# A change to a kernel

A Trainium2 kernel in raw Bass. Each change is traced through the code before it is run; then its result is given, and at the end why.

## The inputs

From the reference program:

~~~python
kernel_name = 'mk_audio_tower_d1_tok_audfeat512_r4_9bf9b0'
~~~

The reference program's inputs, by name, type and shape:

~~~text
x: float32 [32, 256, 64]
L0_tok_kernel: float32 [9, 64, 128]
L0_tok_bias: float32 [128]
L0_attn_in_proj_w: float32 [128, 644]
L0_attn_conv_w: float32 [384, 1, 4]
L0_attn_conv_b: float32 [384]
L0_attn_dt_bias: float32 [4]
L0_attn_A_log: float32 [4]
L0_attn_D_skip: float32 [4]
L0_attn_norm_w: float32 [256]
L0_attn_out_proj_w: float32 [256, 128]
L0_ffn_ln_in_g: float32 [128]
L0_ffn_ln_in_b: float32 [128]
L0_ffn_router_w: float32 [128, 16]
L0_ffn_router_b: float32 [16]
L0_ffn_ew1: float32 [16, 128, 512]
L0_ffn_eb1: float32 [16, 512]
L0_ffn_ew2: float32 [16, 512, 128]
L0_ffn_eb2: float32 [16, 128]
L0_ffn_sw1: float32 [128, 256]
L0_ffn_sb1: float32 [256]
L0_ffn_sw2: float32 [256, 128]
L0_ffn_sb2: float32 [128]
L0_ffn_ff_ln_g: float32 [128]
L0_ffn_ff_ln_b: float32 [128]
L0_ffn_ff_w1: float32 [128, 512]
L0_ffn_ff_b1: float32 [512]
L0_ffn_ff_w2: float32 [512, 128]
L0_ffn_ff_b2: float32 [128]
~~~

## The kernel

This version passes the check below. Parts that the changes do not touch are left out, as marked.

~~~python
import concourse.bass as bass
from concourse import mybir
from collections import namedtuple
from contextlib import ExitStack
Unit = namedtuple("Unit", "u n q")
def skewed(eng, body, units, turns=2):
    def unit(i, c):
        return Unit(turns * i + c, i + c // turns, c % turns)
    body(unit(0, 0), None, None)
    body(unit(0, 1), unit(0, 0), None)
    for c in range(turns):
        body(unit(0, c + 2), unit(0, c + 1), unit(0, c))
# ... lines 13 to 30 left out
def ahead(eng, front, back, units, lead, turns=2):
    def unit(i, c):
        return Unit(turns * i + c, i + c // turns, c % turns)
    def both(i, c):
        back(unit(i, c))
# ... lines 36 to 46 left out
    for c in range(steps, units):
        back(unit(0, c))
def later(eng, counter, value):
    if not isinstance(value, int) or value > 0:
        eng.wait_ge(counter, value)
def audio_tower(nc, x2, tok_kernel, tok_bias, in_proj, conv_w, conv_b, dt_bias, A_log, D_skip, norm_w,
# ... lines 53 to 61 left out
    SEQS, LIN, CIN, TAPS = 32, 256, 64, 9
    L = LIN - TAPS + 1
    F = 128
    CH = L // 2
    UNITS = SEQS // 2
    NCH = 2 * SEQS
    UT = 2 * L
    NH, HD, NS = 4, 64, 64
    DI = NH * HD
    KC = 4
    PADL = KC - 1
# ... lines 73 to 78 left out
    T = SEQS * L
# ... lines 80 to 93 left out
    with ctx:
        def sb(name, shape, dt=fp32):
            return ctx.enter_context(nc.sbuf_tensor(name, shape, dt))
        def sem(name):
            return ctx.enter_context(nc.semaphore(name))
        ident = sb("ident", [128, 128])
        ones_col = sb("ones_col", [128, 1])
        minus_half = sb("minus_half", [128, 64])
        euler = sb("euler", [128, 16])
        eps_row = sb("eps_row", [128, 4])
        keep = sb("keep", [CH, 4 * NH])
        wait_carrier = sb("wait_carrier", [1, 1])
# ... lines 106 to 111 stand in the diff
        d_col = sb("d_col", [128, 2])
        nw = sb("nw", [128, 2])
        scale = sb("scale", [CH, NCH])
        lng = sb("lng", [128, 1])
        lnb = sb("lnb", [128, 1])
        rw = sb("rw", [128, E])
        rb = sb("rb", [CH, E])
        w_s1 = sb("w_s1", [128, DSH])
        b_s1 = sb("b_s1", [128, 2])
        w_s2 = sb("w_s2", [128, 2, F])
        b_s2 = sb("b_s2", [CH, F])
# ... lines 123 to 141 left out
        TAIL = sb("TAIL", [1, E], i32)
        st3 = sb("st3", [CH, 4, 6])
        mv3 = sb("mv3", [CH, 4, 2])
        ve3 = sb("ve3", [CH, 4])
        rs3 = sb("rs3", [CH, 4])
        ve8 = sb("ve8", [CH, 8])
        rs8 = sb("rs8", [CH, 8])
        zero_src = sb("zero_src", [128, F + 1])
        idx = [sb(f"idx{q}", [128, 16], i32) for q in range(2)]
        seen = sb("seen", [CH, E])
        seen16 = sb("seen16", [CH, E], bf16)
# ... lines 153 to 159 stand in the diff
        def take(parts, *shape):
            n = 1
            for k in shape:
                n *= k
            v = arena[0:parts, pos[0]:pos[0] + n]
            pos[0] += n
            assert pos[0] <= ARENA, pos[0]
            if len(shape) == 2:
                v = v.rearrange("p (a b) -> p a b", b=shape[1])
            if len(shape) == 3:
                v = v.rearrange("p (a b c) -> p a b c", b=shape[1], c=shape[2])
            return v
        def take_pair(name, shape):
            n = 1
            for k in shape[1:]:
                n *= k
            pair = []
            for part in ("hi", "lo"):
                pos[0] += pos[0] % 8 and 8 - pos[0] % 8
                pair.append(nc.alloc_sbuf_tensor_at(f"{name}_{part}", shape, mybir.dt.float32r,
                                                    offset=arena_at + 4 * pos[0]))
                pos[0] += n
                assert pos[0] <= ARENA, pos[0]
            return pair
        pos[0] = 0
        weights_at = 12800
        x_all = take(128, 2 * SEQS, CIN)
        x_sq = take(128, 2 * SEQS, CIN)
        sq = take(128, 2 * SEQS)
        wsq = take(CH, NCH)
        wnorm = take(CH, NCH)
        small = take(CH, NCH)
        wmix = take(CH, NCH)
# ... lines 193 to 199 stand in the diff
        assert pos[0] <= weights_at
        pos[0] = 0
        xin = [take(128, 4, 128) for _ in range(2)]
        v_t = take(CH, 4 * F)
        v_b = take(CH, 4 * F)
        hn = take(CH, 4, F)
        Z = [take(128, 2, UT) for _ in range(2)]
        XT = [take(128, 2, UT) for _ in range(2)]
        BT = [take(64, UT) for _ in range(2)]
        CT = [take(64, UT) for _ in range(2)]
        dt = [take(CH, 4 * NH) for _ in range(2)]
        dec = [take(CH, 4, NH) for _ in range(2)]
        Xd = take(CH, 4, DI)
        L0 = take(CH, NH, L)
        L1 = take(CH, NH, CH)
        M0 = take(CH, NH, L)
        M1 = take(CH, NH, CH)
        Tg = take(128, 2, UT)
        Yg = take(128, 2, UT)
        Sq = take(128, 2, UT)
# ... lines 220 to 229 left out
        rq = take(CH, 16)
        ss = take(CH, 16)
        s2 = take(CH, 16)
        pa = take(CH, 16)
        pb = take(CH, 16)
        tt = take(CH, 16)
        dA = take(CH, 16)
        ee2 = take(CH, 16)
        pos[0] = max(pos[0], weights_at)
        diag2 = take(CH, 2, L)
        tokw = take(128, 5, F)
# ... lines 241 to 250 stand in the diff
        key = take(CH, 8, E)
        oh = take(CH, 8, 2, E)
        lg2 = take(CH, 8, E)
        slot = take(CH, 8, E)
        pick = take(CH, 16, E)
        k1 = take(CH, 8)
        slot_f = take(CH, 16)
        newly = take(CH, E)
        mask = take(CH, 4 * E).bitcast(bf16)
        pos[0] = choosing_at
        cnt = take(128, E)
# ... lines 262 to 272 left out
        assert pos[0] <= ARENA
# ... lines 274 to 287 left out
        fhT = take(128, UT)
        FH = take(128, NF, UT)
# ... lines 290 to 293 left out
        psum = ctx.enter_context(nc.psum_tensor("psum", [128, 8, 512], fp32))
# ... lines 295 to 302 left out
        ld_ssm = sem("ld_ssm")
# ... lines 304 to 317 left out
        splits = [(w_in, [v[:, :] for v in w_in2]), (w_tap, [v[:, :, :] for v in w_tap2])]
        def rows(v, parts):
            return v.rearrange("(a n) -> a n", a=1).partition_broadcast(parts) if len(v.shape) == 1 else v
        with nc.Block() as block:
            @block.sync
            def _(sp):
                for n in range(XPARTS):
                    g = slice(n * NCH // XPARTS, (n + 1) * NCH // XPARTS)
                    sp.dma_start(x_all[:, g, :], x2[:, 0:CIN].rearrange("(n p) c -> p n c", p=128)[:, g, :])\
                        .then_inc(ld_x[n], 16)
                kw = tok_kernel.rearrange("k c f -> c k f")
                sp.dma_start(tokw[0:64, 0:5, :], kw[:, 0:TAPS:2, :]).then_inc(ld_tok, 16)
# ... lines 330 to 335 stand in the diff
                                 (w_out, out_proj.rearrange("(c p) f -> p c f", p=128))):
                    with nc.allow_non_contiguous_dma(reason="small vectors"):
                        sp.dma_start(dst, src).then_inc(ld_ssm, 16)
            @block.gpsimd
            def _(pool):
                nc.gpsimd.memset(zero_src[:, 0:F], 0.0)
                nc.gpsimd.memset(zero_src[:, F:F + 1].bitcast(i32), NO_ROW).then_inc(zeros_ready, 1)
                nc.gpsimd.memset(minus_half[:, :], -0.5)
                nc.gpsimd.memset(euler[:, :], EXP1)
                nc.gpsimd.memset(eps_row[:, :], EPS)
                nc.gpsimd.memset(ones_col[:, :], 1.0)
# ... lines 347 to 368 left out
                    out=ident[:, :], in_=ident[:, :], compare_op=ALU.not_equal, fill=1.0, base=0,
                    pattern=[[-1, 128]], channel_multiplier=1))
                for j in range(2):
                    for c in range(2):
                        v = band[:, 2 * j + c, :]
                        last = nc.gpsimd.affine_select(out=v, in_=v, compare_op=ALU.is_ge, fill=0.0,
                                                       base=TAPS - 1 - 128 * j + CH * c,
                                                       pattern=[[1, CH]], channel_multiplier=-1)
                last.then_inc(bands_ready, 1)
                nc.gpsimd.affine_select(out=diag2[:, :, 0:CH], in_=diag2[:, :, 0:CH],
                                        compare_op=ALU.not_equal, fill=1.0, base=0,
# ... lines 380 to 386 stand in the diff
                    last = nc.gpsimd.tensor_scalar(a_neg[:, j, :], a_neg[:, 0, :], -1.0, 0.0,
                                                   ALU.mult, ALU.add)
                last.then_inc(a_ready, 1)
            @block.scalar
            def _(act):
                for n in range(XPARTS):
                    g = slice(n * NCH // XPARTS, (n + 1) * NCH // XPARTS)
                    act.wait_ge(ld_x[n], 16)
# ... lines 395 to 401 stand in the diff
            @block.tensor
            def _(pe):
                pe.wait_ge(row_squares_ready, 1)
                pe.wait_ge(bands_ready, 1)
                pe.wait_ge(ld_tok, 48)
                sqv = sq.rearrange("p (b j) -> p j b", j=2)
                for c in range(2):
                    for j in range(2):
                        last = nc.tensor.matmul(psum[0:CH, 0, c * SEQS:(c + 1) * SEQS],
                                                band[:, 2 * j + c, :], sqv[:, j, :],
                                                start=(j == 0), stop=(j == 1))
                last.then_inc(windows_ready, 1)
            @block.vector
            def _(dve):
                nc.vector.memset(keep[:, :], 1.0)
                nc.vector.memset(seen[:, :], 0.0)
                nc.vector.memset(seen16[:, :], 0.0)
                link(dve, dve_step, nc.vector.memset(wait_carrier[:, :], 0.0))
                nc.vector.memset(keep[0:1, :].rearrange("p (b c h) -> p b c h", b=2, c=2)[:, :, 0, :], 0.0)
                for q in range(2):
                    for part in hnT2[q]:
                        nc.vector.memset(part[:, :, 0:PADL].bitcast(fp32), 0.0)
                for n in range(XPARTS):
                    g = slice(n * NCH // XPARTS, (n + 1) * NCH // XPARTS)
# ... lines 426 to 435 stand in the diff
                    nc.vector.tensor_scalar(w_out[:, c, :], w_out[:, c, :], nw[:, c:c + 1], None, ALU.mult)
                dve.wait_ge(windows_ready, 1)
                nc.vector.tensor_scalar(wsq.rearrange("p (b c) -> p c b", c=2),
                                        psum[0:CH, 0, 0:NCH].rearrange("p (c b) -> p c b", c=2),
                                        0.0, None, ALU.max).then_inc(wsq_ready, 1)
                dve.wait_ge(wnorm_ready, 1)
                nc.vector.tensor_scalar(wmix, wnorm, 1.0, None, ALU.is_lt)
                link(dve, dve_step, nc.vector.tensor_scalar(small, wnorm, TOK_EPS, None, ALU.add))
                link(dve, dve_step, nc.vector.reciprocal(wsq, small))
                link(dve, dve_step, nc.vector.tensor_scalar(small, wmix, -1.0, 1.0, ALU.mult, ALU.add))
                link(dve, dve_step, nc.vector.tensor_tensor(wsq, wsq, small, ALU.mult))
                link(dve, dve_step, nc.vector.tensor_tensor(wsq, wsq, wmix, ALU.add))
                link(dve, dve_step, nc.vector.tensor_scalar(scale[:, :], wsq, LAM, None, ALU.mult))
                for n, (full, (hi, lo)) in enumerate(splits):
                    dve.wait_ge(hi_ready, n + 1)
# ... lines 451 to 457 stand in the diff
                 "lg_ready up_psum up_used ffn_scaled down_psum moe_ready staged mask_ready ranks_psum "
                 "slots_ready idx_ready seen_ready total_psum tail_ready entry_ready entry_psum "
                 "diff_ready gate_ready wload tails_filled")
        s = {n: sem("a_" + n) for n in names.split()}
# ... lines 462 to 468 stand in the diff
        def routed(t):
            return ROUTE_AT.index(t) if t in ROUTE_AT else None
        def routed_before(t):
            return len([m for m in ROUTE_AT if m < t])
        def group_of(u):
            return [u in g for g in GROUPS].index(True)
        def rows_of(u):
            return slice(4 * F * u, 4 * F * (u + 1))
        with nc.Block() as block:
            x2t = x2.rearrange("(n p) c -> p n c", p=128)
            @block.sync
# ... lines 480 to 516 left out
            def _(pe):
                def product(o, stationary, moving, start, stop):
                    nc.tensor.matmul(o, stationary[0], moving[0], start=start, stop=False)
                    nc.tensor.matmul(o, stationary[0], moving[1], start=False, stop=False)
                    return nc.tensor.matmul(o, stationary[1], moving[0], start=False, stop=stop)
# ... lines 522 to 544 left out
                    later(pe, S.slots_ready, routed_before(t + 1))
                    for j in range(4):
                        last = nc.tensor.transpose(psum[:, 0, j * CH:(j + 1) * CH], hn[:, j, :],
                                                   ident[0:CH, 0:CH])
                    last.then_inc(S.hnT_psum, 1)
                def dt_projection(b, t):
                    pe.wait_ge(S.hnT_ready, b + 1)
                    pe.wait_ge(S.tanh_done, b + 1)
                    later(pe, S.moe_ready, t - 3)
                    for j in range(4):
                        t0 = PADL + CH * (j % 2)
                        last = product(psum[0:CH, 1, 128 * j:128 * j + 128],
# ... lines 557 to 576 stand in the diff
                    if what == "z":
                        last = product(o, [v[:, part * 128:(part + 1) * 128] for v in w_in2],
                                       [v[:, :, PADL:] for v in hnT2[b % 2]], True, True)
                    else:
                        for w in range(KC):
                            last = product(o, [v[:, w, part * 128:(part + 1) * 128] for v in w_tap2],
# ... lines 583 to 589 stand in the diff
                            col = j * DI + k * 128
                            last = nc.tensor.transpose(psum[0:CH, 5 + col // 512,
                                                            col % 512:col % 512 + 128],
                                                       XT[b % 2][:, k, j * CH:(j + 1) * CH], ident[:, :])
                    last.then_inc(S.px_ready, 1)
                def scores(c, n):
                    w = 2 * c + n
                    if n == 0:
# ... lines 598 to 604 stand in the diff
                    nc.tensor.matmul(psum[0:CH, 4, L:L + CH], BT[c % 2][:, t0 + CH:t0 + L],
                                     CT[c % 2][:, t0 + CH:t0 + L], start=True, stop=True)\
                        .then_inc(S.g_ready, 1)
                def decays(c, n):
                    w = 2 * c + n
                    if n == 0:
                        pe.wait_ge(S.xd_ready, c + 1)
                        pe.wait_ge(S.dec_ready, c + 1)
                    else:
                        pe.wait_ge(S.scan_done, w)
                    for h in range(NH):
                        for k in range(2):
                            col = (h % 2) * L + k * CH
# ... lines 618 to 620 left out
                    last.then_inc(S.pb_ready, 1)
                def mix(c, n):
# ... lines 623 to 628 left out
                    for h in range(NH):
                        p, k = (h % 2) * 64, h // 2
                        o = psum[p:p + 64, 7, k * L:(k + 1) * L]
                        nc.tensor.matmul(o, Xd[:, 2 * n, h * HD:(h + 1) * HD], M0[:, h, :],
                                         start=True, stop=False)
                        last = nc.tensor.matmul(o[:, CH:L], Xd[:, 2 * n + 1, h * HD:(h + 1) * HD],
# ... lines 635 to 659 left out
                    for j in range(4):
                        last = nc.tensor.transpose(psum[:, 0, j * CH:(j + 1) * CH],
                                                   x_st[d % NXS][0:CH, j, 0, 0:F], ident[0:CH, 0:CH])
                    last.then_inc(S.hhT_psum, 1)
                def logits(d):
                    if d == 0:
                        pe.wait_ge(ld_ffn, 16 * 15)
                    pe.wait_ge(S.hhT_ready, d + 1)
                    for j in range(4):
                        last = nc.tensor.matmul(psum[0:CH, 0, j * E:(j + 1) * E],
                                                hhT[:, j * CH:(j + 1) * CH], rw[:, :], start=True, stop=True)
# ... lines 671 to 677 stand in the diff
                        nc.tensor.matmul(psum[:, 2 + k, 0:UT], w_s1[:, k * 128:(k + 1) * 128], hhT,
                                         start=True, stop=True).then_inc(S.up_psum, 1)
                def shared_down(d, a, b):
                    if d == 0:
                        pe.wait_ge(S.ffn_scaled, 1)
                    pe.wait_ge(S.up_used, 2 * d + 2)
                    if a is not None:
                        pe.wait_ge(S.tanh_done, a + 1)
                    elif b is not None:
                        pe.wait_ge(S.dtu_ready, b + 1)
                    else:
# ... lines 689 to 700 left out
                    later(pe, S.lg_ready, GROUPS[m][-1] + 1)
                    n = 4 * len(GROUPS[m])
                    o = psum[0:CH, 0, 128:128 + n * E]
                    nc.tensor.matmul(o, tri[:, :], mask[:, 0:n * E], start=True, stop=False)
                    for g in range(1, n):
                        nc.tensor.matmul(o[:, g * E:n * E], ones_sq[:, 0:CH], mask[:, 0:(n - g) * E],
                                         start=False, stop=False)
                    nc.tensor.matmul(o.rearrange("p (g e) -> p g e", e=E),
                                     ones_sq[:, 0:CH], seen16[:, :].unsqueeze(1).broadcast_to([CH, n, E]),
                                     start=False, stop=True).then_inc(S.ranks_psum, 1)
                for t in range(STEPS):
# ... lines 712 to 729 stand in the diff
                pe.wait_ge(S.seen_ready, len(GROUPS))
                pe.wait_ge(S.lg_ready, UNITS)
                pe.wait_ge(S.moe_ready, UNITS)
                nc.tensor.matmul(psum[:, 0, 0:E], ones_sq[:, :], seen16[:, :], start=True, stop=True)\
                    .then_inc(S.total_psum, 1)
                pe.wait_ge(S.entry_ready, 1)
                for n in range(4):
                    last = nc.tensor.transpose(psum[0:1, 1, n * 128:(n + 1) * 128], entry[:, n:n + 1],
                                               ident[:, :])
                last.then_inc(S.entry_psum, 1)
            @block.scalar
            def _(act):
                def x_copy(a):
                    act.wait_ge(S.xT_psum, a + 1)
                    later(act, S.conv_done, a)
                    nc.scalar.activation(xT, psum[:, 0, :], ACT.Copy).then_inc(S.xT_ready, 1)
                def tanh(a):
                    act.wait_ge(S.conv_done, a + 1)
                    later(act, S.biased, a)
                    for j in range(4):
                        last = nc.scalar.activation(v_t[:, j * F:(j + 1) * F], psum[0:CH, 1, j * F:(j + 1) * F],
                                                    ACT.Tanh, scale=scale[:, 4 * a + j:4 * a + j + 1])
                    last.then_inc(S.tanh_done, 1)
                def relu(a):
                    act.wait_ge(S.biased, a + 1)
# ... lines 755 to 779 stand in the diff
                        later(act, S.pr_ready, c)
                    nc.scalar.activation(Sq[:, :, n * L:(n + 1) * L], Yg[:, :, n * L:(n + 1) * L],
                                         ACT.Square).then_inc(S.sq_ready, 1)
                def hhT_copy(d):
                    if d == 0:
                        act.wait_ge(ld_ffn, 16 * 15)
                    act.wait_ge(S.hhT_psum, d + 1)
                    nc.scalar.activation(hhT, psum[:, 0, 0:UT], ACT.Identity, scale=lng[:, 0:1],
                                         bias=lnb[:, 0:1]).then_inc(S.hhT_ready, 1)
                def stage(d):
                    act.wait_ge(S.xst_ready, d + 1)
# ... lines 791 to 796 left out
                def shared_silu(d):
                    later(act, S.down_psum, d)
                    for k in range(2):
                        act.wait_ge(S.up_psum, 2 * d + k + 1)
                        nc.scalar.activation(SH[:, k, :], psum[:, 2 + k, 0:UT], ACT.Silu,
                                             bias=b_s1[:, k:k + 1]).then_inc(S.up_used, 1)
                def residual_input(d):
                    act.wait_ge(S.aff_ready, d + 1)
                    for j in range(4):
                        h = Hb[:, 4 * F * d + j * F:4 * F * d + (j + 1) * F]
                        nc.scalar.activation(h, h, ACT.Identity, scale=r1p[:, 4 * d + j:4 * d + j + 1],
# ... lines 808 to 825 stand in the diff
                nc.scalar.activation(LG[:, :], LG[:, :], ACT.Exp, scale=1.0 / TEMP)
                nc.scalar.activation(e2, gsum, ACT.Exp, scale=1.0 / TEMP).then_inc(S.gate_ready, 1)
            @block.gpsimd
            def _(pool):
                last_slot = pool.to_reg(SLOTS - 1)
                def add_bias(a):
                    pool.wait_ge(S.tanh_done, a + 1)
                    later(pool, S.h_ready, a)
                    nc.gpsimd.tensor_tensor(v_b.rearrange("p (j f) -> p j f", f=F),
                                            v_t.rearrange("p (j f) -> p j f", f=F),
                                            tokb[:, :].unsqueeze(1).broadcast_to([CH, 4, F]),
                                            ALU.add).then_inc(S.biased, 1)
                def exp_of(b):
                    pool.wait_ge(S.nab_ready, b + 1)
                    nc.gpsimd.tensor_tensor(ee, euler[0:CH, :], nab, ALU.pow).then_inc(S.exp_ready, 1)
                def rstd_of(a):
                    pool.wait_ge(S.stats_ready, a + 1)
                    link(pool, S.pool_link, nc.gpsimd.tensor_tensor(ve, mv[:, :, 1], eps_row[0:CH, 0:4], ALU.add))
                    nc.gpsimd.tensor_tensor(rstd, ve, minus_half[0:CH, 0:4], ALU.pow)\
                        .then_inc(S.rstd_ready, 1)
                def decay_of(b):
                    pool.wait_ge(S.dt_ready, b + 1)
                    later(pool, S.pb_ready, 2 * (b - 1))
                    link(pool, S.pool_link, nc.gpsimd.tensor_tensor(
                        dA, dt[b % 2], a_neg[:, :, :].rearrange("p j h -> p (j h)"), ALU.mult))
                    link(pool, S.pool_link, nc.gpsimd.tensor_tensor(ee2, euler[0:CH, :], dA, ALU.pow))
                    nc.gpsimd.tensor_tensor(dec[b % 2].rearrange("p j h -> p (j h)"), ee2, keep[:, :],
                                            ALU.mult).then_inc(S.dec_ready, 1)
# ... lines 854 to 859 stand in the diff
                                            Z[c % 2][:, :, n * L:(n + 1) * L], ALU.mult)\
                        .then_inc(S.yg_ready, 1)
                def rr_of(c):
                    pool.wait_ge(S.ms_ready, c + 1)
                    nc.gpsimd.tensor_tensor(rr, ms, minus_half[0:CH, 0:4], ALU.pow).then_inc(S.rr_ready, 1)
                def rs8_of(c):
                    pool.wait_ge(S.ve8_ready, c + 1)
                    nc.gpsimd.tensor_tensor(rs8[:, :], ve8[:, :], minus_half[0:CH, 0:8], ALU.pow)\
                        .then_inc(S.rs8_ready, 1)
                def scatter(u, js):
                    g = group_of(u)
# ... lines 871 to 896 left out
            def _(dve):
                V = nc.vector
                def own(ins):
                    link(dve, S.dve_link, ins)
                def hn_rest(a):
                    dve.wait_ge(S.hn_hi_ready, a + 1)
                    V.tensor_tensor(hnT2[a % 2][1][:, :, PADL:],
                                    psum[:, 0, 0:UT].rearrange("p (b t) -> p b t", b=2),
                                    hnT2[a % 2][0][:, :, PADL:].bitcast(fp32),
# ... lines 906 to 923 left out
                def dt_first(b):
# ... lines 925 to 931 left out
                    later(dve, S.exp_ready, b)
                    V.scalar_tensor_tensor(nab, uu, -1.0, uu, ALU.mult, ALU.min)\
                        .then_inc(S.nab_ready, 1)
                def dt_rest(b):
                    dve.wait_ge(S.exp_ready, b + 1)
                    own(V.tensor_scalar(qq, ee, 2.0, None, ALU.add))
                    own(V.reciprocal(rq, qq))
                    own(V.tensor_tensor(ss, ee, rq, ALU.mult))
                    own(V.tensor_tensor(s2, ss, ss, ALU.mult))
                    own(V.tensor_scalar(pa, s2, 1.0 / 15, None, ALU.mult))
                    src, dst = pa, pb
                    for k in (13, 11, 9, 7, 5, 3):
                        own(V.scalar_tensor_tensor(dst, src, 1.0 / k, s2, ALU.add, ALU.mult))
                        src, dst = dst, src
                    own(V.scalar_tensor_tensor(tt, src, 1.0, ss, ALU.add, ALU.mult))
# ... lines 947 to 952 stand in the diff
                    later(dve, S.y_psum, 2 * b)
                    V.tensor_tensor(Xd.rearrange("p j (h d) -> p (j h) d", d=HD),
                                    psum[0:CH, 5:7, :].rearrange("p k (g d) -> p (k g) d", d=HD),
                                    dt[b % 2].unsqueeze(2).broadcast_to([CH, 4 * NH, HD]),
                                    ALU.mult).then_inc(S.xd_ready, 1)
                def scans(c, n):
                    w = 2 * c + n
                    dve.wait_ge(S.pb_ready, w + 1)
                    for g in range(2):
                        V.tensor_tensor_scan(
                            L0.rearrange("p h t -> p (h t)")[:, g * 2 * L:(g + 1) * 2 * L],
                            psum[0:CH, 5 + g, 0:2 * L], diag2.rearrange("p h t -> p (h t)"),
                            0.0, ALU.mult, ALU.add)
                    for h in range(NH):
                        col = (h % 2) * L + CH
                        last = V.tensor_tensor_scan(L1[:, h, :], psum[0:CH, 5 + h // 2, col:col + CH],
                                                    ident[0:CH, 0:CH], 0.0, ALU.mult, ALU.add)
                    last.then_inc(S.scan_done, 1)
                def decayed_scores(c, n):
                    w = 2 * c + n
                    dve.wait_ge(S.scan_done, w + 1)
                    dve.wait_ge(S.g_ready, w + 1)
                    later(dve, S.y_psum, w)
                    V.tensor_tensor(M0, L0, psum[0:CH, 4, 0:L].unsqueeze(1).broadcast_to([CH, NH, L]),
                                    ALU.mult)
                    V.tensor_tensor(M1, L1, psum[0:CH, 4, L:L + CH].unsqueeze(1)
                                    .broadcast_to([CH, NH, CH]), ALU.mult).then_inc(S.m_ready, 1)
                def skip_add(c, n):
# ... lines 981 to 984 left out
                    for k in range(2):
                        last = V.scalar_tensor_tensor(
                            Tg[:, k, n * L:(n + 1) * L], XT[c % 2][:, k, n * L:(n + 1) * L], d_col[:, k:k + 1],
                            psum[:, 7, k * L:(k + 1) * L], ALU.mult, ALU.add)
# ... lines 989 to 993 left out
                def mean_squares(c):
                    dve.wait_ge(S.pr_ready, c + 1)
                    V.tensor_scalar(ms, psum[0:CH, 4, 480:484], 1.0 / DI, EPS, ALU.mult, ALU.add)\
# ... lines 997 to 1086 left out
                    V.tensor_copy(idx[m % 2][0:CH, 0:2 * n], slot_f[:, 0:2 * n]).then_inc(S.idx_ready, 1)
                for q in range(NXS):
                    V.memset(x_st[q].rearrange("p j k f -> p (j k f)")[96:128, :], 0.0)\
                        .then_inc(S.st_zeroed, 1)
                for t in range(STEPS):
                    a, b, c, d = at(t, 0), at(t, 1), at(t, 2), at(t, 3)
                    if t == 3:
                        dve.wait_ge(ld_ffn, 16 * 15)
                        V.tensor_scalar(b_s2[:, :], b_s2[:, :], 0.25, None, ALU.mult)
                        V.tensor_scalar(w_s2[:, :, :], w_s2[:, :, :], 0.25, None, ALU.mult)\
                            .then_inc(S.ffn_scaled, 1)
                    m = routed(t)
# ... lines 1099 to 1104 stand in the diff
                    if c is not None: skip_add(c, 0); scans(c, 1); decayed_scores(c, 1)
                    if a is not None: stats(a)
                    if d is not None: logits(d)
                    if m is not None: slots(m)
                    if c is not None: skip_add(c, 1)
                    if a is not None: norm(a)
                    if b is not None: x_scale(b)
                    if c is not None: sum_squares(c); mean_squares(c); residual(c)
                    if d is not None: shared_out(d)
                    if a is not None: hn_rest(a)
                    if c is not None: new_stats(c)
                dve.wait_ge(S.total_psum, 1)
# ... lines 1117 to 1156 left out
        with nc.Block() as block:
# ... lines 1158 to 1194 left out
            def _(act):
                def act_up(t):
                    act.wait_ge(X.up_psum, t.u + 1)
                    later(act, X.down_psum, t.u - 1)
                    for k in range(NF):
                        last = nc.scalar.activation(EHT[t.q % 2][:, k * 128:(k + 1) * 128],
                                                    psum[:, 2 + t.q % 2, k * 128:(k + 1) * 128],
                                                    ACT.Silu, bias=w1_blk[t.q % 4][:, DH + k:DH + k + 1])
# ... lines 1203 to 1237 left out
        D = namedtuple("D", names)(*[sem("d_" + n) for n in names.split()])
        y_here = (D.y0, D.y1)
        stored = (D.st0, D.st1)
        with nc.Block() as block:
# ... lines 1242 to 1326 left out
            def _(pe):
                def body(a, b, c):
# ... lines 1329 to 1344 left out
                    if b:
                        pe.wait_ge(D.fhT_ready, b.u + 1)
                        for k in range(NF):
                            nc.tensor.matmul(psum[:, 1 + k, 0:UT], w_f1[:, k * 128:(k + 1) * 128], fhT,
# ... lines 1349 to 1351 left out
            def _(act):
                def body(a, b, c):
                    if b:
                        act.wait_ge(D.fhT_psum, b.u + 1)
                        later(act, D.up_psum, 4 * b.u)
                        nc.scalar.activation(fhT, psum[:, 0, 0:UT], ACT.Identity, scale=fg[:, 0:1],
                                             bias=fbb[:, 0:1]).then_inc(D.fhT_ready, 1)
# ... lines 1359 to 1361 left out
                        for k in range(NF):
# ... lines 1363 to 1365 left out
                            nc.scalar.activation(FH[:, k, :], psum[:, 1 + k, 0:UT], ACT.Silu,
                                                 bias=b_f1[:, k:k + 1]).then_inc(D.up_used, 1)
                skewed(act, body, UNITS)
def kernel(**inputs):
# ... lines 1370 to 1376 left out
    arrays = {
        "x2": np.concatenate([x, np.concatenate([x[1:], x[:1]], axis=0)], axis=1),
        "tok_kernel": w["L0_tok_kernel"], "tok_bias": w["L0_tok_bias"],
        "in_proj": w["L0_attn_in_proj_w"], "conv_w": w["L0_attn_conv_w"].reshape(384 * 4),
# ... lines 1381 to 1400 left out
~~~

## The check

Each version is built for the chip and then run in the instruction-level simulator with its race detector on. The run must end, and the outputs must be finite and agree with the reference within bounds. A version can fail by a data race, a semaphore race, a deadlock, NaN or inf, wrong values, a read of memory that it has not written, or a refusal by the build. The simulator fills memory that was never written with NaN and refuses most reads of bytes that still belong to an earlier tile.

## Change 1, to the kernel above

~~~diff
--- before.py
+++ after.py
@@ -106,6 +106,7 @@
         tokb = sb("tokb", [CH, F])
         row_ids = sb("row_ids", [CH, 2 * NCH], i32)
         cb = sb("cb", [128, 3])
+        cw_bc = sb("cw_bc", [128, KC])
         dtb = sb("dtb", [CH, NH])
         a_log = sb("a_log", [CH, NH])
         a_neg = sb("a_neg", [CH, 4, NH])
@@ -153,7 +154,7 @@
         Hb = sb("Hb", [CH, NCH * F])
         MOE = sb("MOE", [CH, UNITS * 512])
         LG = sb("LG", [CH, NCH * E])
-        ARENA = 31770
+        ARENA = 31762
         arena_at = nc.sbuf_base
         arena = sb("arena", [128, ARENA])
         pos = [0]
@@ -193,7 +194,7 @@
         band = take(128, 4, CH)
         cw = take(128, 384 * KC)
         w_in = take(F, 644)
-        w_tap = take(F, KC, 384)
+        w_tap = take(F, KC, 256)
         iota_i = take(128, E).bitcast(i32)
         iota_r = take(128, E).bitcast(i32)
         iota_b = take(128, 2).bitcast(i32)
@@ -241,10 +242,11 @@
         w_out = take(128, 2, F)
         xT = take(128, 4 * 128)
         w_in2 = take_pair("w_in", [F, 644])
-        w_tap2 = take_pair("w_tap", [F, KC, 384])
+        w_tap2 = take_pair("w_tap", [F, KC, 256])
         hnT2 = [take_pair(f"hnT{q}", [128, 2, L + PADL]) for q in range(2)]
         routed_at = pos[0]
         hhT = take(128, UT)
+        bc_sum = take(128, 2, L)
         SH = take(128, 2, UT)
         x_st = [take(128, 4, 2, F + 1) for _ in range(NXS)]
         choosing_at = pos[0]
@@ -330,6 +332,7 @@
                 sp.dma_start(tokw[64:128, 0:4, :], kw[:, 1:TAPS:2, :]).then_inc(ld_tok, 16)
                 sp.dma_start(tokb[:, :], rows(tok_bias, CH)).then_inc(ld_tok, 16)
                 for dst, src in ((w_in, in_proj), (cw, rows(conv_w, 128)), (cb[:, :], conv_b),
+                                 (cw_bc[:, :], conv_w[256 * KC:384 * KC].rearrange("(p k) -> p k", k=KC)),
                                  (dtb[:, :], rows(dt_bias, CH)), (a_log[:, :], rows(A_log, CH)),
                                  (d_col[0:64, :], rows(D_skip[0:4:2], 64)),
                                  (d_col[64:128, :], rows(D_skip[1:4:2], 64)), (nw[:, :], norm_w),
@@ -380,7 +383,7 @@
                                         pattern=[[0, 2], [-1, CH]], channel_multiplier=1)
                 nc.gpsimd.affine_select(out=tri[:, :], in_=tri[:, :], compare_op=ALU.is_ge, fill=1.0,
                                         base=0, pattern=[[-1, CH]], channel_multiplier=1)
-                pool.wait_ge(ld_ssm, 16 * 9)
+                pool.wait_ge(ld_ssm, 16 * 10)
                 link(pool, pool_step, nc.gpsimd.tensor_tensor(a_neg[:, 0, :], euler[0:CH, 0:NH], a_log[:, :],
                                                               ALU.pow))
                 for j in range(3, -1, -1):
@@ -395,7 +398,7 @@
                     nc.scalar.activation(x_sq[:, g, :], x_all[:, g, :], ACT.Square).then_inc(squares_ready, 1)
                 act.wait_ge(wsq_ready, 1)
                 nc.scalar.activation(wnorm, wsq, ACT.Sqrt).then_inc(wnorm_ready, 1)
-                act.wait_ge(ld_ssm, 16 * 9)
+                act.wait_ge(ld_ssm, 16 * 10)
                 act.wait_ge(folded, 1)
                 for full, (hi, lo) in splits:
                     nc.scalar.activation(hi, full, ACT.Copy).then_inc(hi_ready, 1)
@@ -426,10 +429,10 @@
                     dve.wait_ge(squares_ready, n + 1)
                     last = nc.vector.tensor_reduce(sq[:, g], x_sq[:, g, :], AX.X, ALU.add)
                 last.then_inc(row_squares_ready, 1)
-                dve.wait_ge(ld_ssm, 16 * 9)
+                dve.wait_ge(ld_ssm, 16 * 10)
                 cwv = cw.rearrange("p (c k) -> p k c", k=KC)
                 for k in range(KC):
-                    last = nc.vector.tensor_tensor(w_tap[:, k, :], w_in[:, DI:DI + 384], cwv[:, k, :],
+                    last = nc.vector.tensor_tensor(w_tap[:, k, :], w_in[:, DI:DI + 256], cwv[:, k, 0:256],
                                                    ALU.mult)
                 last.then_inc(folded, 1)
                 for c in range(2):
@@ -451,7 +454,7 @@
                     nc.vector.tensor_tensor(lo, full, hi.bitcast(fp32), ALU.subtract)
         names = ("x_in0 x_in1 xT_psum hn_hi_ready xT_ready conv_done tanh_done biased h_ready "
                  "stats_ready rstd_ready hn_ready hnT_psum hnT_ready pd_ready dtu_ready ip_ready ip_used "
-                 "nab_ready exp_ready dt_ready dec_ready px_ready xd_ready g_ready pb_ready scan_done "
+                 "bc_psum bc_begun bc_used bct_ready nab_ready exp_ready dt_ready dec_ready px_ready xd_ready g_ready pb_ready scan_done "
                  "m_ready y_psum t_ready yg_ready sq_ready sq_summed po_ready pr_ready ms_ready rr_ready "
                  "po_used dve_link pool_link "
                  "spare_filled st_zeroed ve8_ready rs8_ready xst_ready aff_ready hhT_psum hhT_ready lg_psum "
@@ -462,7 +465,7 @@
         S = namedtuple("S", s)(**s)
         x_in = (S.x_in0, S.x_in1)
         scattered = [sem(f"scattered{q}") for q in range(NXS)]
-        chunks = (("z", 0, 3), ("x", 0, 2), ("x", 1, 2), ("z", 1, 3), ("bc", 2, 3))
+        chunks = (("x", 0, 2), ("x", 1, 2), ("z", 0, 3), ("z", 1, 3))
         STEPS = UNITS + 6
         def at(t, lag):
             return t - lag if 0 <= t - lag < UNITS else None
@@ -557,20 +560,22 @@
                                        [v[:, j // 2, t0:t0 + CH] for v in hnT2[b % 2]],
                                        [v[:, 516:644] for v in w_in2], True, True)
                     last.then_inc(S.pd_ready, 1)
+                def bc_projection(b):
+                    later(pe, S.ip_used, 4 * b)
+                    product(psum[:, 3, 0:UT], [v[:, 512:640] for v in w_in2],
+                            [v[:, :, PADL:] for v in hnT2[b % 2]], True, True).then_inc(S.bc_psum, 1)
                 def projection(b, k, d):
                     what, part, bank = chunks[k]
                     if k == 0:
-                        later(pe, S.ip_used, 5 * b)
-                    if k == 1:
-                        later(pe, S.ip_used, 5 * b - 2)
+                        later(pe, S.ip_used, 4 * b - 2)
                         if d is not None:
                             later(pe, S.up_used, 2 * d - 1)
+                    if k == 1:
+                        pe.wait_ge(S.ip_used, 4 * b + 1)
                     if k == 2:
-                        pe.wait_ge(S.ip_used, 5 * b + 2)
+                        pe.wait_ge(S.bc_used, b + 1)
                     if k == 3:
-                        pe.wait_ge(S.ip_used, 5 * b + 1)
-                    if k == 4:
-                        pe.wait_ge(S.ip_used, 5 * b + 4)
+                        pe.wait_ge(S.ip_used, 4 * b + 3)
                         if d is not None:
                             pe.wait_ge(S.up_used, 2 * d + 2)
                     o = psum[:, bank, 0:UT]
@@ -583,7 +588,7 @@
                                            [v[:, :, w:w + L] for v in hnT2[b % 2]], w == 0, w == KC - 1)
                     last.then_inc(S.ip_ready, 1)
                 def x_rows(b):
-                    pe.wait_ge(S.ip_used, 5 * b + 3)
+                    pe.wait_ge(S.ip_used, 4 * b + 2)
                     later(pe, S.scan_done, 2 * b)
                     for j in range(4):
                         for k in range(2):
@@ -598,7 +603,7 @@
                         later(pe, S.ms_ready, c)
                     else:
                         pe.wait_ge(S.m_ready, w)
-                    pe.wait_ge(S.ip_used, 5 * c + 5)
+                    pe.wait_ge(S.bct_ready, c + 1)
                     t0 = n * L
                     nc.tensor.matmul(psum[0:CH, 4, 0:L], BT[c % 2][:, t0:t0 + CH], CT[c % 2][:, t0:t0 + L],
                                      start=True, stop=True)
@@ -671,7 +676,7 @@
                     last.then_inc(S.lg_psum, 1)
                 def shared_up(d, b):
                     if b is not None:
-                        pe.wait_ge(S.ip_used, 5 * b + 4)
+                        pe.wait_ge(S.ip_used, 4 * b + 3)
                     else:
                         later(pe, S.up_used, 2 * d)
                     for k in range(2):
@@ -712,18 +717,18 @@
                     a, b, c, d = at(t, 0), at(t, 1), at(t, 2), at(t, 3)
                     m = routed(t)
                     if c is not None: scores(c, 0); decays(c, 0)
-                    if b is not None: dt_projection(b, t); projection(b, 0, None)
+                    if b is not None: dt_projection(b, t); bc_projection(b)
                     if a is not None: x_transposes(a)
-                    if b is not None: projection(b, 1, d)
+                    if b is not None: projection(b, 0, d)
                     if a is not None: conv(a, b)
                     if d is not None: hh_transposes(d, a, t)
                     if c is not None: mix(c, 0); scores(c, 1); decays(c, 1)
                     if m is not None: ranks(m, d)
                     if d is not None: logits(d)
-                    if b is not None: projection(b, 2, None); projection(b, 3, None); x_rows(b)
+                    if b is not None: projection(b, 1, None); projection(b, 2, None); x_rows(b)
                     if d is not None: shared_up(d, b)
                     if c is not None: mix(c, 1)
-                    if b is not None: projection(b, 4, d)
+                    if b is not None: projection(b, 3, d)
                     if c is not None: output(c)
                     if d is not None: shared_down(d, a, b)
                     if a is not None: hn_transposes(a, d, t)
@@ -755,25 +760,31 @@
                     nc.scalar.activation(Hb[:, rows_of(a)], v_b, ACT.Relu).then_inc(S.h_ready, 1)
                 def hnT_copy(a):
                     act.wait_ge(S.hnT_psum, a + 1)
-                    later(act, S.ip_ready, 5 * (a - 1))
+                    later(act, S.ip_ready, 4 * (a - 1))
                     nc.scalar.activation(hnT2[a % 2][0][:, :, PADL:],
                                          psum[:, 0, 0:UT].rearrange("p (b t) -> p b t", b=2),
                                          ACT.Copy).then_inc(S.hn_hi_ready, 1)
                 def silu(b, k):
-                    act.wait_ge(S.ip_ready, 5 * b + k + 1)
+                    act.wait_ge(S.ip_ready, 4 * b + k + 1)
                     if k == 0:
                         later(act, S.yg_ready, 2 * (b - 1))
                     what, part, bank = chunks[k]
                     i = psum[:, bank, 0:UT]
                     if what == "z":
                         nc.scalar.activation(Z[b % 2][:, part, :], i, ACT.Silu).then_inc(S.ip_used, 1)
-                    elif what == "x":
+                    else:
                         nc.scalar.activation(XT[b % 2][:, part, :], i, ACT.Silu, bias=cb[:, part:part + 1])\
                             .then_inc(S.ip_used, 1)
-                    else:
-                        nc.scalar.activation(BT[b % 2], i[0:64, :], ACT.Silu, bias=cb[0:64, 2:3])
-                        nc.scalar.activation(CT[b % 2], i[64:128, :], ACT.Silu, bias=cb[64:128, 2:3])\
-                            .then_inc(S.ip_used, 1)
+                def bc_begin(b):
+                    act.wait_ge(S.bc_psum, b + 1)
+                    later(act, S.bct_ready, b)
+                    nc.scalar.activation(bc_sum.rearrange("p b t -> p (b t)"), psum[:, 3, 0:UT], ACT.Identity,
+                                         scale=cw_bc[:, KC - 1:KC], bias=cb[:, 2:3]).then_inc(S.bc_begun, 1)
+                def bc_silu(b):
+                    act.wait_ge(S.bc_used, b + 1)
+                    i = bc_sum.rearrange("p b t -> p (b t)")
+                    nc.scalar.activation(BT[b % 2], i[0:64, :], ACT.Silu)
+                    nc.scalar.activation(CT[b % 2], i[64:128, :], ACT.Silu).then_inc(S.bct_ready, 1)
                 def square(c, n):
                     act.wait_ge(S.yg_ready, 2 * c + n + 1)
                     if n == 0:
@@ -808,18 +819,19 @@
                                              bias=nmr[:, 4 * d + j:4 * d + j + 1])
                 for t in range(STEPS):
                     a, b, c, d = at(t, 0), at(t, 1), at(t, 2), at(t, 3)
+                    if b is not None: bc_begin(b)
+                    if a is not None: x_copy(a)
                     if b is not None: silu(b, 0)
-                    if a is not None: x_copy(a)
-                    if b is not None: silu(b, 1)
                     if d is not None: stage(d)
+                    if b is not None: bc_silu(b)
                     if a is not None: tanh(a)
                     if d is not None: hhT_copy(d)
                     if a is not None: relu(a)
                     if c is not None: square(c, 0)
-                    if b is not None: silu(b, 2); silu(b, 3)
+                    if b is not None: silu(b, 1); silu(b, 2)
                     if d is not None: shared_silu(d)
                     if c is not None: square(c, 1)
-                    if b is not None: silu(b, 4)
+                    if b is not None: silu(b, 3)
                     if d is not None: residual_input(d)
                     if a is not None: hnT_copy(a)
                 act.wait_ge(S.diff_ready, 1)
@@ -854,6 +866,7 @@
                 def gate(c, n):
                     pool.wait_ge(S.t_ready, 2 * c + n + 1)
                     if n == 0:
+                        pool.wait_ge(S.ip_used, 4 * c + 4)
                         later(pool, S.po_ready, c)
                         later(pool, S.sq_ready, 2 * c)
                     nc.gpsimd.tensor_tensor(Yg[:, :, n * L:(n + 1) * L], Tg[:, :, n * L:(n + 1) * L],
@@ -947,6 +960,16 @@
                     own(V.tensor_scalar(qq, uu, 0.0, None, ALU.max))
                     V.scalar_tensor_tensor(dt[b % 2], tt, 2.0, qq, ALU.mult, ALU.add)\
                         .then_inc(S.dt_ready, 1)
+                def bc_taps(b):
+                    dve.wait_ge(S.bc_begun, b + 1)
+                    u = psum[:, 3, 0:UT].rearrange("p (b t) -> p b t", b=2)
+                    for back in range(1, KC):
+                        o = bc_sum[:, :, back:]
+                        last = V.scalar_tensor_tensor(o, u[:, :, 0:L - back], cw_bc[:, KC - 1 - back:KC - back], o,
+                                                      ALU.mult, ALU.add)
+                        if back < KC - 1:
+                            own(last)
+                    last.then_inc(S.bc_used, 1)
                 def x_scale(b):
                     dve.wait_ge(S.px_ready, b + 1)
                     dve.wait_ge(S.dt_ready, b + 1)
@@ -1099,6 +1122,7 @@
                     if c is not None: scans(c, 0)
                     if b is not None: dt_first(b)
                     if c is not None: decayed_scores(c, 0)
+                    if b is not None: bc_taps(b)
                     if d is not None: normed(d)
                     if m is not None: choose(m)
                     if b is not None: dt_rest(b)
~~~

### Trace

1. Hunks in order.
- `cw_bc` [128,4] is added and ARENA goes from 31770 to 31762.
- `w_tap` and both halves of `w_tap2` shrink from 384 to 256 columns; `bc_sum` [128,2,248] is added after `hhT`.
- One DMA is added on `ld_ssm`, and three waits go from 16*9 to 16*10.
- The fold covers 256 columns.
- Four semaphores are added: bc_psum, bc_begun, bc_used, bct_ready.
- `chunks` now holds x0, x1 in bank 2 and z0, z1 in bank 3. `bc_projection` writes bank 3, and every ip_used/ip_ready factor goes from 5 to 4.
- `scores` waits on bct_ready.
- ACT gets `bc_begin` and `bc_silu`; Pool `gate` waits on ip_used; DVE gets `bc_taps`.

2. Space. The setup area loses 512 words. The pair loses 1024, so `routed_at` falls by 1024. `bc_sum` adds 496, so `choosing_at` falls by 528. `cw_bc` takes 16 bytes and the arena gives back 32. `SH`, `x_st` and everything taken from `choosing_at` sit lower, while ARENA fell by only 8 words. Lines 262-287 are left out; nothing printed shows another view over `bc_sum`. `take_pair` still rounds to 8 words.

3. Loads. The tuple list holds w_in, cw, cb, cw_bc, dtb, a_log, two d_col halves, nw and w_out, which is ten. Each adds 16, giving 160, and all three printed waits ask for 160. The source `conv_w[1024:1536]` viewed as (128, 4) gives channel 256+p, tap k. That matches `cwv`, where word c*4+k is channel c, tap k. `cw_bc` is first read in the second block, after ACT and DVE waited for 160 in the first.

4. Arithmetic. Previously tap w used `hnT2[..., w:w+L]`, so w=3 is the current time (PADL=3) and w=3-back is back steps earlier. Now `bc_begin` gives u*cw[3]+cb. The loop adds `u[:, :, 0:L-back]` times column `KC-1-back` into `bc_sum[:, :, back:]`: back=1 uses column 2, back=2 column 1, back=3 column 0. The missing early terms were zero pads. The middle dimension b=2 keeps the two sequences apart. Is the stationary slice right? The old part 2 was w_in columns 256+256..640, and the new slice is 512:640. Bias is now in the sum, so the plain Silu in `bc_silu` is right and must not add it again.

5. Operand legality. `scalar_tensor_tensor` takes u from PSUM, o from SBUF and a [128,1] SBUF scalar. The Trainium skill's PSUM page allows one PSUM tensor input for VectorE, and there is one. All start at partition 0. Input o and output o are the same elements in place. All dtypes are fp32. `bc_silu` reads SBUF from partition 64 into CT at partition 0; the old form made the same shift from PSUM, though the skill does not state a rule on that shift. The output of `bc_projection` is 496 fp32 columns, within one bank.

6. DVE neighbours. Tap 1, 2 and 3 each read and rewrite `bc_sum`; the skill's VectorE page says the drain does not protect a same-engine read after write. `own(last)` is issued for back=1 and 2, so the next reads are linked. back=3 increments bc_used, on which the consumers wait.

7. `bc_sum` across units. b=0: `bc_begin(0)` has no reuse wait. For b=1 it waits bct_ready>=1, put on the CT activation after both reads. DVE's taps of unit 0 finished before that, since `bc_silu(0)` waited bc_used>=1. No overlap is left.

8. Bank 3. At b=5, d=3, t=6: `bc_projection(5)` waits ip_used>=20, so z1 of unit 4 has been read. shared_up(2) used bank 3 in step 5; `projection(4,3,2)` waited up_used>=6 before it ran, on PE earlier. z0 (k=2) waits bc_used>=6, which follows bc_begun>=6, so ACT and DVE reads are both over. shared_up(3) waits ip_used>=23: x0, x1, z0 used. z1 waits 23 and up_used>=8. For b=0 the waits are 0, 1, 3, all sound.

9. Bank 2. x0 of unit 5 waits ip_used>=18, which is x1 of unit 4, and up_used>=5, which is shared_up(2) k=0. x1 waits 21. x_rows waits 22, both XT halves. All match.

10. The tail. At t=17, b is None, c=15, d=14. `shared_up(14, None)` waits only up_used>=28, and `scores` no longer implies ip_used for z1. Can bank 3 be overwritten while silu(15,3) reads it? ACT ran silu(15,3) at t=16 and `hhT_copy(14)` at t=17; ScalarE's queue is strict FIFO per the skill's TensorE page. PE `logits(14)` waits hhT_ready>=15 ahead of shared_up. So the read lies before the write.

11. What else leaned on the old `scores` wait? Z: `gate` now waits ip_used>=4c+4, which covers z1. XT in `skip_add`: its product follows px and x_rows, at 4c+2. BT/CT: bct_ready sits on the CT write, after BT.

12. Reuse of doubled buffers. silu(b,0) writes XT[b%2] after yg_ready>=2(b-1), meaning gates of unit b-2 are done, and so mix and scores of b-2. `bc_silu(b)` follows silu(b,0) on ACT, so BT/CT are covered. Z writes come later still. hnT_copy(a) waits ip_ready>=4(a-1), the last chunk of a-2; bc and dt products of that unit precede it on PE, where matmuls complete in order.

13. Deadlock. At step t PE issues the bc product before x_transposes and x0; ACT asks in the order bc_psum, xT_psum, ip_ready(4b+1). The orders agree. DVE reaches `bc_taps` after dt_first and decayed_scores(c,0), whose products come from PE at or before dt_projection, with mix(c-1,1) one step back. It needs only bc_begin, first on ACT. ACT `stage(d)` stands before `bc_silu` and waits on DVE `normed(d)`, which follows bc_taps, not bc_silu. PE proj k=2 waits bc_used, already reached. hhT_copy follows bc_silu, whose only new wait is bc_used. Pool's new wait is on ACT's previous step. At b=0, with c and d None, the chain is shorter. No cycle appears.

14. Semaphore names: each of the four has one incrementing engine (PE, ACT, DVE, ACT) and rising counts. Left-out lines 522-544, 635-659 and 689-700 could hold an old factor; nothing printed shows one.

15. Weighing. No printed line produces a fault. The riskiest new access is shared_up's bank 3 write at t=17 after the `scores` wait changed, closed by `pe.wait_ge(S.hhT_ready, d + 1)` with ACT's order. Second is the z1 read, closed by `pool.wait_ge(S.ip_used, 4 * c + 4)`. The forecast is a pass, with residual doubt over left-out overlays.

Verdict before the run: it passes the check (chance of passing: 84 in 100).

### Result

The version passed the check. It also gave the right result on a Trainium2 chip.

## Why change 1 passed

A near version failed with a data race:

~~~text
RaceCondition: Single-core race (core 0)
READ(arena) without proper synchronization with prior op WRITE(arena) which is Activation instruction #383, but this READ is only synchronized with Activation instructions through #382.
Prior Instruction I-4348 : ACT Activation wait:S[a_ip_ready]>=64 out=[dt.float32@arena_set+4048:[[31762, 128], [1, 496]]] in=[dt.float32@psum_set+1536:[[4096, 128], [1, 496]], 0, 1, 0] func=ActivationFunctionType.Silu  update:S[a_ip_used]++1
[cut]
~~~

From that version to this one:

~~~diff
--- before.py
+++ after.py
@@ -867,4 +867,5 @@
                     pool.wait_ge(S.t_ready, 2 * c + n + 1)
                     if n == 0:
+                        pool.wait_ge(S.ip_used, 4 * c + 4)
                         later(pool, S.po_ready, c)
                         later(pool, S.sq_ready, 2 * c)
~~~

The kernel before the change had `scores` wait for all five chunks of its unit (`5 * c + 5`), so Z was complete before `gate` read it. Now `scores` waits on `bct_ready`, which ACT raises before `silu(b, 1)`, `silu(b, 2)` and `silu(b, 3)`. `gate` therefore needs `pool.wait_ge(S.ip_used, 4 * c + 4)`.

The near version lacks only that line. Its message names the Activation that waits for `a_ip_ready` >= 64 and raises `a_ip_used`: 4*15+3+1 = 64, so `silu(15, 3)`. Its output at word 4048 is 1024+3*512 = 2560 for Z[0], plus 992 for Z[1], plus 496 for part 1: `Z[1][:, 1, :]`. It reads PSUM at 1536, bank 3. The printed part of the message does not name the reader; `gate(15, 0)` is the likely one, since the added line orders exactly it.

Earlier units are covered on PE: `bc_projection(c + 1)` waits for `ip_used` >= 4c+4 ahead of `mix(c, 0)`, whose result leads to `gate`. At t=17 b is None, so nothing carries that order for unit 15. With the line, the wait is for 64. The rule, that a cross-engine read needs a semaphore path from the write, stands in the Trainium skill's architecture page; the message reports a READ without proper synchronization with the prior WRITE.

The trace in hindsight. The forecast was right. Step 11 decided it: it asked what had leaned on the old `scores` wait and closed Z with the `gate` line. It did not note that only unit 15 depends on that line, because `bc_projection` covers units 0 to 14. Step 15 ranked the bank 3 write first and the z1 read second; the near run shows the second is real.

The counts recompute: 528 words, 160, 20, 18, 23, 28. Step 13 on `stage(d)` waiting for `normed(d)` rests on left-out lines, as does step 2 on overlays. The pass settles for the checker the overlay doubt of step 2 and the old-factor doubt of step 14; the chip run gave the right result, which also answers step 5's partition shift in this kernel.

To carry over. When a split pipeline stage lets an early wait move to a new, earlier semaphore, list every buffer the old wait also covered and check its readers at the last unit, where the next unit's waits no longer supply the order.
